# A change to a kernel

A Trainium2 kernel in raw Bass. Each change is traced through the code before it is run; then its result is given, and at the end why.

## The inputs

From the reference program:

~~~python
kernel_name = 'mk_decoder_preln_d4_seqx_r4_38baa7'
~~~

The reference program's inputs, by name, type and shape:

~~~text
x: float32 [16, 128, 256]
ctx_768: float32 [16, 128, 192]
L0_attn_Wq: float32 [256, 256]
L0_attn_bq: float32 [256]
L0_attn_Wk: float32 [256, 256]
L0_attn_bk: float32 [256]
L0_attn_Wv: float32 [256, 256]
L0_attn_bv: float32 [256]
L0_attn_Wo: float32 [256, 256]
L0_attn_bo: float32 [256]
L0_xattn_Wq: float32 [256, 256]
L0_xattn_bq: float32 [256]
L0_xattn_Wk: float32 [192, 256]
L0_xattn_bk: float32 [256]
L0_xattn_Wv: float32 [192, 256]
L0_xattn_bv: float32 [256]
L0_xattn_Wo: float32 [256, 256]
L0_xattn_bo: float32 [256]
L0_xattn_ln_gamma: float32 [256]
L0_xattn_ln_beta: float32 [256]
L0_ffn_Wr: float32 [256, 32]
L0_ffn_br: float32 [32]
L0_ffn_Wg_s: float32 [256, 128]
L0_ffn_bg_s: float32 [128]
L0_ffn_Wu_s: float32 [256, 128]
L0_ffn_bu_s: float32 [128]
L0_ffn_Wd_s: float32 [128, 256]
L0_ffn_bd_s: float32 [256]
L0_ffn_Wg: float32 [32, 256, 128]
L0_ffn_bg: float32 [32, 128]
L0_ffn_Wu: float32 [32, 256, 128]
L0_ffn_bu: float32 [32, 128]
L0_ffn_Wd: float32 [32, 128, 256]
L0_ffn_bd: float32 [32, 256]
L1_attn_W_q: float32 [256, 256]
L1_attn_W_k: float32 [256, 256]
L1_attn_W_v: float32 [256, 256]
L1_attn_W_o: float32 [256, 256]
L1_attn_centers: float32 [16, 64, 16]
L1_attn_log_scales: float32 [16, 64]
L1_attn_amplitudes: float32 [16, 64]
L1_xattn_Wq: float32 [256, 1024]
L1_xattn_Wk: float32 [192, 1024]
L1_xattn_Wv: float32 [192, 1024]
L1_xattn_Wo: float32 [1024, 256]
L1_xattn_bo: float32 [256]
L1_ffn_w_gate: float32 [1024, 256]
L1_ffn_w_up: float32 [1024, 256]
L1_ffn_w_down: float32 [256, 1024]
L2_attn_norm_w: float32 [256]
L2_attn_out_w_blk: float32 [256, 512]
L2_attn_out_b_blk: float32 [256]
L2_attn_f_in_w: float32 [1288, 256]
L2_attn_f_conv_w: float32 [768, 4]
L2_attn_f_conv_b: float32 [768]
L2_attn_f_dt_bias: float32 [8]
L2_attn_f_A_log: float32 [8]
L2_attn_f_D: float32 [8]
L2_attn_f_gnorm_w: float32 [512]
L2_attn_f_out_w: float32 [256, 512]
L2_attn_b_in_w: float32 [1288, 256]
L2_attn_b_conv_w: float32 [768, 4]
L2_attn_b_conv_b: float32 [768]
L2_attn_b_dt_bias: float32 [8]
L2_attn_b_A_log: float32 [8]
L2_attn_b_D: float32 [8]
L2_attn_b_gnorm_w: float32 [512]
L2_attn_b_out_w: float32 [256, 512]
L2_xattn_Wq: float32 [256, 512]
L2_xattn_Wk: float32 [192, 512]
L2_xattn_Wv: float32 [192, 512]
L2_xattn_Wout: float32 [512, 256]
L2_xattn_bout: float32 [256]
L2_ffn_Wg: float32 [256, 8]
L2_ffn_W1: float32 [8, 256, 512]
L2_ffn_W2: float32 [8, 512, 256]
L3_attn_proj_w: float32 [256, 256]
L3_attn_proj_b: float32 [256]
L3_attn_wq: float32 [16, 16, 16]
L3_attn_wk: float32 [16, 16, 16]
L3_xattn_Wq: float32 [256, 512]
L3_xattn_Wk: float32 [192, 512]
L3_xattn_Wv: float32 [192, 512]
L3_xattn_Wo: float32 [512, 256]
L3_xattn_bo: float32 [256]
L3_ffn_W_fc: float32 [1024, 256]
L3_ffn_b_fc: float32 [1024]
L3_ffn_A_fc: float32 [16, 256]
L3_ffn_B_fc: float32 [1024, 16]
L3_ffn_W_proj: float32 [256, 1024]
L3_ffn_b_proj: float32 [256]
L3_ffn_A_proj: float32 [16, 1024]
L3_ffn_B_proj: float32 [256, 16]
~~~

## The kernel

This version passes the check below. Parts that the changes do not touch are left out, as marked.

~~~python
from contextlib import ExitStack, contextmanager
import itertools
from itertools import count
import numpy as np
import concourse.bass as bass
from concourse import mybir
F32 = mybir.dt.float32
BF16 = mybir.dt.bfloat16
I32 = mybir.dt.int32
ALU = mybir.AluOpType
ACT = mybir.ActivationFunctionType
AX = mybir.AxisListType
P = 128
BATCH, SEQ, DIM = 16, 128, 256
KD = DIM // P
CTX = 192
GROUP = 4
GROUPS = BATCH // GROUP
GT = GROUP * SEQ
TOKENS = BATCH * SEQ
PAD = 32
# ... lines 22 to 25 left out
def sl(i, n=P):
    return slice(i * n, (i + 1) * n)
# ... lines 28 to 30 left out
        self.turn = self.count = self.names = self.due = 0
        self.side, self.coming, self.issued, self.mine = "left", [], [0, 0], 1
# ... lines 33 to 36 left out
    k.turn = 1 - k.turn
# ... lines 38 to 134 left out
    for _, _, _, engine, _ in jobs:
# ... lines 136 to 138 left out
    def bank(n):
        rows, columns = jobs[n][:2]
        return k.ps[0:rows, banks[n % B], 0:columns]
    @part.tensor
    def _(pe, s):
        for n, job in enumerate(jobs):
# ... lines 145 to 151 left out
        for n, job in enumerate(jobs):
# ... lines 153 to 158 left out
        for n, job in enumerate(jobs):
# ... lines 160 to 198 left out
def feature_jobs(dst, weights, source, rows, width, bias=None, n0=0):
# ... lines 200 to 205 left out
def token_pairs(k, source, rows, j, weights, columns, bias=None):
# ... lines 207 to 210 left out
def residual_jobs(k, g, source, tiles, weights, bias=None):
    jobs = []
    for j in range(GROUP):
        x = k.x[:, bass.ds(g * GROUP + j, 1), :]
        jobs.append((P, DIM, token_pairs(k, source, [P] * tiles, j, weights, slice(0, DIM), bias), "dve",
                     lambda nc, engine, bank, x=x: nc.vector.tensor_tensor(x, bank.rearrange("p (o d) -> p o d", o=1), x, ALU.add)))
# ... lines 217 to 220 left out
        last = nc.vector.bn_stats(k.stats[:, j, :], source(j))
    link(last)
    for j in range(GROUP):
        last = nc.vector.bn_aggr(k.moments[:, j, :], k.stats[:, j, :])
# ... lines 225 to 230 left out
def norm_part(k, g, dst, banks=(0, 1), all_tokens=None):
    nc = k.nc
    part = Part("norm", "step measured rooted normed turned")
    def source(j):
# ... lines 235 to 273 left out
def sb(k, stack, name, shape, dtype=F32):
    k.names += 1
    return stack.enter_context(k.nc.sbuf_tensor(f"{name}_{k.names}", shape, dtype, side=k.side))
# ... lines 277 to 295 left out
def l0_attn(k):
    nc = k.nc
    n = "L0_attn_"
    HEADS = 4
    with ExitStack() as stack:
# ... lines 301 to 307 left out
        side = sb(k, stack, "side", [P, 2])
# ... lines 309 to 349 left out
        for s_ in slots:
            here = list(jobs_of(s_))
# ... lines 352 to 360 left out
        with phase(k, "attention", names) as (block, s_):
# ... lines 362 to 366 left out
            def job_took(engine, job):
                by, at = taken_by[order[job]]
                engine.wait_ge(s_[f"{by}_took"], at)
            @block.tensor
            def _(pe):
# ... lines 372 to 383 left out
                def make(job):
                    kind, g, i = job
                    at = order[job]
                    if at >= 1:
                        by, done = taken_by[at - 1]
# ... lines 389 to 403 left out
                def turn(b, r):
# ... lines 405 to 428 left out
                for s in slots:
                    jobs = jobs_of(s)
                    coming, here, done = 0 <= s + 1 < BATCH, 0 <= s < BATCH, 0 <= s - 1 < BATCH
# ... lines 432 to 526 left out
            def _(act):
# ... lines 528 to 560 left out
                for s in slots:
                    jobs = jobs_of(s)
                    coming, here = 0 <= s + 1 < BATCH, 0 <= s < BATCH
# ... lines 564 to 596 left out
def cross_attention(k, layer, heads, wo_name, bo_name, kept=None, ternary_ahead=False):
    nc = k.nc
    W = heads * 64
    T = W // P
# ... lines 601 to 603 left out
    with ExitStack() as stack:
# ... lines 605 to 659 left out
        with phase(k, "cross", names) as (block, s_):
# ... lines 661 to 672 left out
            def _(pe):
# ... lines 674 to 733 left out
                def turn(n):
# ... lines 735 to 891 left out
            def _(act):
                def root(g):
                    act.wait_ge(s_["measured"], g + 1)
                    nc.scalar.activation(k.rstd[:, :], k.rstd[:, :], ACT.Sqrt).then_inc(s_["rooted"], 1)
# ... lines 896 to 974 left out
class Kept:
    JOBS = [(kind, g, i) for g in range(GROUPS) for kind in ("keys", "values") for i in range(2)]
    PIECES = 3 * len(JOBS)
    def __init__(self, k, stack, layer, ring):
        nc = k.nc
        self.k, self.layer, self.RING = k, layer, ring
        self.keys, self.values = (nc.dram_tensor(f"{layer}_{m}", (GROUPS, P, 4 * 512), F32, kind="Internal").ap().rearrange(
# ... lines 982 to 997 left out
        job, part = divmod(number, 3)
        kind, g, i = self.JOBS[job]
# ... lines 1000 to 1021 left out
        kind, g, i = self.JOBS[job]
# ... lines 1023 to 1037 left out
def l0_xattn(k):
    nc = k.nc
    n = "L0_xattn_"
    HEADS = 4
    LENGTHS, OUTER, INNER = slice(0, 2 * GROUP), slice(2 * GROUP, 3 * GROUP), slice(3 * GROUP, 4 * GROUP)
    with ExitStack() as stack:
# ... lines 1044 to 1049 left out
        side = sb(k, stack, "side", [P, 2])
# ... lines 1051 to 1060 left out
        square, root, inverse = (sb(k, stack, m, [P, 4 * GROUP]) for m in ("square", "root", "inverse"))
# ... lines 1062 to 1115 left out
        with phase(k, "attention", names) as (block, s_):
            def job_took(engine, job):
                by, at = taken_by[order[job]]
# ... lines 1119 to 1125 left out
            def _(pe):
# ... lines 1127 to 1143 left out
                def make(job):
# ... lines 1145 to 1147 left out
                    if job_before(at) is not None:
                        by, done = taken_by[job_before(at)]
# ... lines 1150 to 1170 left out
                def turn(b, r):
# ... lines 1172 to 1195 left out
                for s in slots:
                    first, second, late = jobs_of(s)
                    coming, here, done = 0 <= s + 1 < BATCH, 0 <= s < BATCH, 0 <= s - 1 < BATCH
# ... lines 1199 to 1358 left out
            def _(act):
# ... lines 1360 to 1388 left out
                for s in slots:
                    first, second, late = jobs_of(s)
                    coming, here = 0 <= s + 1 < BATCH, 0 <= s < BATCH
# ... lines 1392 to 1414 left out
            def _(pool):
# ... lines 1416 to 1445 left out
                for half in range(2):
                    g_.memset(v[half][:, :, :, :, :], 0.0).then_inc(s_["cleared"], 1)
# ... lines 1448 to 1462 left out
def l0_ffn(k):
# ... lines 1464 to 1467 left out
    SIZES = (4, 8, 4)
# ... lines 1469 to 1478 left out
    with ExitStack() as stack:
# ... lines 1480 to 1483 left out
        before = sb(k, stack, "before", [P, P])
# ... lines 1485 to 1490 left out
        rows = sb(k, stack, "rows", [P, BATCH, DIM])
        stats, moments = sb(k, stack, "stats", [P, BATCH, 6]), sb(k, stack, "moments", [P, BATCH, 2])
        rstd = sb(k, stack, "rstd", [P, BATCH])
# ... lines 1494 to 1533 left out
        JOBS = (("x", 0, 0), ("x", 0, 1), ("route", 0), ("rank", 0), ("shift", 0), ("own", 0), ("choose", 0),
# ... lines 1535 to 1542 left out
        TAKER = {"x": "act", "route": "act", "choose": "act", "rank": "dve", "shift": "dve", "own": "dve"}
# ... lines 1544 to 1572 left out
        with phase(k, "experts", names) as (block, s), ExitStack() as more:
            for r in range(4):
                s[f"wrote{r}"] = more.enter_context(nc.semaphore(f"experts_wrote{r}"))
            def job_taken(engine, job):
                by, at = taken(job)
                engine.wait_ge(s[f"{by}_took"], at)
            def job_made(engine, job):
                engine.wait_ge(s["made"], JOBS.index(job) + 1)
# ... lines 1581 to 1604 left out
            def _(pool):
# ... lines 1606 to 1623 left out
                for g in range(2):
                    for r in range(4):
                        pool.wait_ge(s[f"wrote{r}"], 16 * len(range(r, BEGIN[g] + TILES[g], 4)))
                    for t in range(FIRST[g], FIRST[g] + SIZES[g]):
                        if t >= 2:
                            pool.wait_ge(s["combined"], t - 1)
                        for c in range(TOP):
                            pool.wait_ge(s["out_taken"], gather_at(g, TOP * (t - FIRST[g]) + c))
                            nc.gpsimd.indirect_dma_start(rows[:, TOP * (t % 2) + c, :], None, back_dram[g][:, :],
                                                         bass.IndirectOffsetOnAxis(index[:, t, c:c + 1], 0)).then_inc(k.gathered[t % 2], 16)
            @block.tensor
            def _(pe):
# ... lines 1636 to 1678 left out
                def turn(m):
# ... lines 1680 to 1682 left out
                    if m % BATCHED == 0:
# ... lines 1684 to 1686 left out
                        _, values = nc.values_load_multi_w_load_instructions(
# ... lines 1688 to 1711 left out
                def turn_hidden(u):
# ... lines 1713 to 1715 left out
                    nc.tensor.transpose(hidden_bank(u), hidden[:, u % 2, :], k.ident[:, :]).then_inc(s["hidden_turned"], 1)
# ... lines 1717 to 1739 left out
            def _(act):
                def root():
                    act.wait_ge(s["measured"], 1)
                    tiles = slice(GROUP, BATCH)
                    nc.scalar.activation(rstd[:, tiles], rstd[:, tiles], ACT.Sqrt).then_inc(s["rooted"], 1)
                def take_job(job):
# ... lines 1746 to 1748 left out
                    if kind == "x":
                        out, source, function = xT[i][:, job[2], :], bank, ACT.Copy
                    elif kind == "route":
# ... lines 1752 to 1754 left out
                        source, function = bank[:, 0:E * SIZES[i]], ACT.Sigmoid
                    else:
                        if i == 0:
                            act.wait_ge(s["padded"], 1)
                        out, source, function = chosenT[i][0:E + 1, :], bank[0:E + 1, :], ACT.Copy
                    nc.scalar.activation(out, source, function).then_inc(s["act_took"], 1)
                def copy(m):
# ... lines 1762 to 1764 left out
                    nc.scalar.activation(tileT[:, m % 2, :], turned_bank(m), ACT.Copy).then_inc(s["tile_copied"], 1)
# ... lines 1766 to 1785 left out
            def _(dve):
                v = nc.vector
                link = Link(dve, s["step"])
                def norm():
# ... lines 1790 to 1799 left out
                    v.reciprocal(rstd[:, both], rstd[:, both]).then_inc(s["measured"], 1)
                    dve.wait_ge(s["rooted"], 1)
                    for t in tiles:
                        v.tensor_scalar(rows[:, t, :], k.x[:, t, :], moments[:, t, 0:1], rstd[:, t:t + 1], ALU.subtract, ALU.mult).then_inc(s["normed"], 1)
                def split_biases():
# ... lines 1805 to 1810 left out
                    for part in (1, 2):
                        source = biases if part == 1 else bias_rest
# ... lines 1813 to 1818 left out
                def mark(g):
                    T = SIZES[g]
# ... lines 1821 to 1846 left out
                def rank(g):
                    T = SIZES[g]
# ... lines 1849 to 1908 left out
                def combine(t, c):
                    if c == 0:
                        dve.wait_ge(k.gathered[t % 2], 16 * TOP * (t // 2 + 1))
# ... lines 1912 to 1941 left out
def l2_ffn(k):
# ... lines 1943 to 1952 left out
    with ExitStack() as stack:
# ... lines 1954 to 1956 left out
        same, earlier, before, inner, order = (sb(k, stack, m, [P, P]) for m in ("same", "earlier", "before", "inner", "order"))
# ... lines 1958 to 1962 left out
        rows = sb(k, stack, "rows", [P, BATCH, DIM])
        stats, moments = sb(k, stack, "stats", [P, BATCH, 6]), sb(k, stack, "moments", [P, BATCH, 2])
        rstd = sb(k, stack, "rstd", [P, BATCH])
# ... lines 1966 to 2012 left out
        with phase(k, "route", names) as (block, s), ExitStack() as more:
# ... lines 2014 to 2040 left out
            def _(pe):
# ... lines 2042 to 2066 left out
                nc.tensor.transpose(probs_bank, probs[:, :], k.ident[:, :]).then_inc(s["flipped"], 1)
# ... lines 2068 to 2076 left out
                nc.tensor.transpose(chosen_bank, tied[:, :], k.ident[:, :]).then_inc(s["sent"], 1)
# ... lines 2078 to 2086 left out
                def turn(i):
# ... lines 2088 to 2127 left out
            def _(act):
                for job in range(2):
                    kept.take(act, job, kept_banks(job), staging)
                act.wait_ge(s["measured"], 1)
                nc.scalar.activation(rstd[:, :], rstd[:, :], ACT.Sqrt).then_inc(s["rooted"], 1)
                for pair in range(BATCH // 2):
# ... lines 2134 to 2136 left out
                    nc.scalar.activation(xT[:, pair % 2, :, :, :].rearrange("p j a t -> p (j a t)"), norm_bank(pair), ACT.Copy).then_inc(s["copied"], 1)
# ... lines 2138 to 2142 left out
                nc.scalar.activation(probsT[:, :], probs_bank, ACT.Copy).then_inc(s["unflipped"], 1)
# ... lines 2144 to 2151 left out
            def _(dve):
# ... lines 2153 to 2161 left out
                v.reciprocal(rstd[:, :], rstd[:, :]).then_inc(s["measured"], 1)
                dve.wait_ge(s["rooted"], 1)
# ... lines 2164 to 2242 left out
def l3_ffn(k):
# ... lines 2244 to 2249 left out
    with ExitStack() as stack:
# ... lines 2251 to 2262 left out
        rstd = sb(k, stack, "rstd", [P, BATCH])
# ... lines 2264 to 2267 left out
        with phase(k, "feed", names) as (block, s):
# ... lines 2269 to 2276 left out
            def _(pe):
                def turn_peaks(which):
                    pe.wait_ge(s["peaked"], which + 1)
                    nc.tensor.transpose(k.ps[0:1, DOWN[0], 0:P], size[:, which, 0:1], k.ident[:, :]).then_inc(s["turned"], 1)
# ... lines 2281 to 2283 left out
                def turn(g):
# ... lines 2285 to 2352 left out
            def _(dve):
# ... lines 2354 to 2371 left out
                def measure(tiles):
# ... lines 2373 to 2380 left out
                    v.reciprocal(rstd[:, these], rstd[:, these]).then_inc(s["measured"], 1)
                def normalise(g):
                    dve.wait_ge(s["rooted"], min(g, 1) + 1)
# ... lines 2384 to 2417 left out
            def _(act):
                def root(part, tiles):
                    act.wait_ge(s["measured"], part + 1)
                    nc.scalar.activation(rstd[:, tiles], rstd[:, tiles], ACT.Sqrt).then_inc(s["rooted"], 1)
                def take_x(g):
# ... lines 2423 to 2425 left out
                    nc.scalar.activation(xT[g % 2][:, :, :].rearrange("p k t -> p (k t)"),
                                         k.ps[:, TURN[0]:TURN[1] + 1, :].rearrange("p k t -> p (k t)"), ACT.Copy).then_inc(s["x_took"], 1)
# ... lines 2428 to 2433 left out
                root(0, slice(0, GROUP))
                take_x(0)
                landed(k, act)
                for g in range(GROUPS):
                    for m in range(M):
                        gelu(g, m)
                        if g == 0 and m == 4:
                            root(1, slice(GROUP, BATCH))
                    if g + 1 < GROUPS:
                        take_x(g + 1)
def l1_attn(k):
    nc = k.nc
    H, D, C = 16, 16, 64
    PAIRS, T, R = H // 2, 2, 4
    VW, PW = D + 1, 2 * D
    n = "L1_attn_"
    yield []
    with ExitStack() as stack:
# ... lines 2452 to 2454 left out
        wo, d = weights(k, stack, n + "W_o", KD, DIM)
        centers, where = sb(k, stack, "centers", [P, T, P]), sb(k, stack, "where", [P, T, P])
        key_centers, key_where = sb(k, stack, "key_centers", [P, T, P]), sb(k, stack, "key_where", [P, T, P])
        scales, amplitude, shift = (sb(k, stack, m, [P, PAIRS]) for m in ("scales", "amplitude", "shift"))
        key_scales = sb(k, stack, "key_scales", [P, PAIRS, P])
# ... lines 2460 to 2466 stand in the diff
        TOP, LAST = 8, BATCH - GROUP
        expert_rows = sb(k, stack, "expert_rows", [P, 2, TOP, DIM])
        tables = [(centers[:, :, :], k.w[n + "centers"]), (where[:, :, :], k.w[n + "where"]), (scales[:, :], k.w[n + "log_scales"]),
                  (amplitude[:, :], k.w[n + "amplitudes"]), (key_scales[:, :, :], k.w[n + "key_scales"])]
        squares = near_q[:, 0, 0:T * P].rearrange("p (t c) -> p t c", t=T)
        rest = near_k[:, 0:2, :].rearrange("p a (b c) -> p (a b) c", b=R)
        lengths, key_lengths = k.ps[:, 0:R, 0:T], k.ps[:, 0:R, P:P + T * P].rearrange("p r (t c) -> p r t c", t=T)
        def slot_work(g):
            here, there = 0 <= g < GROUPS, 0 <= g + 1 < GROUPS
            work = []
            for i, kind in enumerate(("k", "k", "q", "q")):
                if here:
                    work.append(("round", kind, g, i % 2))
                if i == 2 and 0 <= g - 1:
# ... lines 2481 to 2490 stand in the diff
                work += [(kind, g, t) for t in range(T) for kind in ("sum", "mix")]
            return work
# ... lines 2493 to 2499 stand in the diff
        def bank(job):
            return k.ps[:, 4 + JOBS.index(job) % 4, :]
        names = "tables wq_in wk_in wv_in wo_in squared_centers summed exped_scales prepared cleared measured rooted normed squared made act_took dve_took rounds exped capped step combined"
        with phase(k, "affinity", names) as (block, s):
            def job_made(engine, job):
                engine.wait_ge(s["made"], JOBS.index(job) + 1)
            def job_taken(engine, job):
                for by in takers(job):
                    engine.wait_ge(s[f"{by}_took"], sum(by in takers(j) for j in JOBS[:JOBS.index(job) + 1]))
            def round_done(engine, name, work):
                engine.wait_ge(s[name], R * (ROUNDS.index(work) + 1))
# ... lines 2511 to 2518 left out
            def _(pe):
                def sum_squares():
                    pe.wait_ge(s["squared_centers"], 1)
                    for t in range(T):
                        for r in range(R):
                            rows = sl(r, PAD)
# ... lines 2525 to 2527 left out
                def measure(work):
# ... lines 2529 to 2533 left out
                    if kind == "k":
                        for r in range(R):
                            every = shift_parts[:, R * t + r, :].unsqueeze(1).broadcast_to([P, GROUP, P])
                            nc.tensor.matmul(k.ps[:, r, :], ones[:, :], every, start=True, stop=False)
                    for part in range(2):
                        source = ((kT, k2) if kind == "k" else (qT, q2))[part][g % 2]
                        table = ((key_centers, key_where) if kind == "k" else (centers, where))[part]
                        if kind == "q":
                            for r in range(R):
                                rows = sl(r, PAD)
                                last = nc.tensor.matmul(k.ps[:, r, :], table[rows, t, :], source[rows, t, :], start=part == 0, stop=part == 1)
                        else:
                            for j in range(GROUP):
                                for r in range(R):
                                    rows = sl(r, PAD)
                                    last = nc.tensor.matmul(k.ps[:, r, sl(j)], source[rows, t, sl(j)], table[rows, t, :], start=False,
                                                            stop=part == 1 and j == GROUP - 1)
                    last.then_inc(s["rounds"], 1)
                def make(job):
# ... lines 2553 to 2555 left out
                    if at >= 4:
                        job_taken(pe, JOBS[at - 4])
                    if kind == "x":
                        pe.wait_ge(s["normed"], g + 1)
                        for j in range(GROUP):
                            last = nc.tensor.transpose(out[:, sl(j)], k.normed[:, j, sl(i)], k.ident[:, :])
                    elif kind in "qk":
                        if g == 0 and i == 0:
                            pe.wait_ge(s[f"w{kind}_in"], 16)
                        job_taken(pe, ("x", g, KD - 1))
                        for kt in range(KD):
                            last = nc.tensor.matmul(out, (wq if kind == "q" else wk)[:, kt, sl(i)], xT[:, kt, :], start=kt == 0, stop=kt == KD - 1)
                    elif kind == "v":
                        if g == 0 and i == 0:
                            pe.wait_ge(s["wv_in"], 16)
                        for kt in range(KD):
                            last = nc.tensor.matmul(out[:, 0:DIM], xT[:, kt, sl(i)], wv[:, kt, :], start=kt == 0, stop=kt == KD - 1)
                    elif kind == "pool":
# ... lines 2574 to 2582 stand in the diff
                            pe.wait_ge(s["wo_in"], 16)
                        for t in range(T):
                            last = nc.tensor.matmul(out[:, 0:DIM], oT[:, t, sl(i)], wo[:, t, :], start=t == 0, stop=t == T - 1)
# ... lines 2586 to 2592 stand in the diff
                                last = nc.tensor.matmul(out[sl(r, PAD), sl(j)], table[:, j, R * i + r, :], near_q[:, R * i + r, sl(j)],
                                                        start=True, stop=True)
                    last.then_inc(s["made"], 1)
                for g in SLOTS:
                    for work in slot_work(g):
# ... lines 2598 to 2606 left out
            def _(act):
                def raise_round(work):
                    _, kind, g, t = work
                    act.wait_ge(s["rounds"], ROUNDS.index(work) + 1)
                    if g:
                        job_made(act, ("pool", g - 1, GROUP - 1) if kind == "k" else ("mix", g - 1, T - 1))
                    for b in range(R):
                        p = R * t + b
                        if kind == "k":
                            done = nc.scalar.activation(near_k[:, p, :], k.ps[:, b, :], ACT.Exp)
                        else:
                            done = nc.scalar.activation(near_q[:, p, :], k.ps[:, b, :], ACT.Exp, bias=shift[:, p:p + 1], scale=scales[:, p:p + 1])
                        done.then_inc(s["exped"], 1)
                def take(job):
                    kind, g, i = job
# ... lines 2622 to 2627 stand in the diff
                    act.wait_ge(s["tables"], 16 * len(tables))
                    nc.scalar.activation(scales[:, :], scales[:, :], ACT.Exp, scale=-2.0).then_inc(s["exped_scales"], 1)
                    nc.scalar.activation(key_scales[:, :, :], key_scales[:, :, :], ACT.Exp, scale=-2.0).then_inc(s["exped_scales"], 1)
                for g in SLOTS:
                    for work in slot_work(g):
                        if work[0] == "round":
                            raise_round(work)
                        elif "act" in takers(work):
                            if work[0] == "x" and work[2] == 0:
                                act.wait_ge(s["measured"], work[1] + 1)
                                nc.scalar.activation(k.rstd[:, :], k.rstd[:, :], ACT.Sqrt).then_inc(s["rooted"], 1)
                            take(work)
                        if work == ("x", 0, KD - 1):
                            raise_scales()
            @block.vector
            def _(dve):
                v = nc.vector
                link = Link(dve, s["step"])
                def prepare():
# ... lines 2647 to 2656 left out
                    for t in range(T):
                        for r in range(R):
                            rows = sl(r, PAD)
                            v.tensor_tensor(key_centers[rows, t, :], centers[rows, t, :], key_scales[rows, R * t + r, :], ALU.mult)
                            last = v.tensor_tensor(key_where[rows, t, :], where[rows, t, :], key_scales[rows, R * t + r, :], ALU.mult)
# ... lines 2662 to 2664 left out
                    for t in range(T):
                        half = slice(R * t, R * t + R)
# ... lines 2667 to 2673 left out
                def cap(work):
                    _, kind, g, t = work
                    at = ROUNDS.index(work)
                    for half in range(2):
                        dve.wait_ge(s["exped"], R * at + 2 * half + 2)
                        tile = (near_k if kind == "k" else near_q)[:, R * t + 2 * half:R * t + 2 * half + 2, :]
# ... lines 2680 to 2682 left out
                def measure(g):
# ... lines 2684 to 2689 left out
                    if g:
                        dve.wait_ge(s["rooted"], g)
                    link(v.tensor_scalar(k.rstd[:, :], k.moments[:, :, 1], LN_EPS, None, ALU.add))
                    v.reciprocal(k.rstd[:, :], k.rstd[:, :]).then_inc(s["measured"], 1)
                def norm(g):
                    dve.wait_ge(s["rooted"], g + 1)
                    if g:
                        job_made(dve, ("x", g - 1, KD - 1))
                    for j in range(GROUP):
                        last = v.tensor_scalar(k.normed[:, j, :], row(g, j), k.moments[:, j, 0:1], k.rstd[:, j:j + 1], ALU.subtract, ALU.mult)
                    last.then_inc(s["normed"], 1)
                def take(job):
                    kind, g, i = job
# ... lines 2703 to 2719 stand in the diff
                        link(v.reciprocal(share[:, i, :], share[:, i, :]))
                        last = v.tensor_tensor(oT[:, i, :], source, share[:, i, :], ALU.mult)
                    last.then_inc(s["dve_took"], 1)
                    if kind == "sum":
                        job_taken(dve, job)
                def combine(i, c):
                    t = LAST + i
                    if c == 0:
                        dve.wait_ge(k.gathered[t % 2], 16 * TOP * (t // 2 + 1))
# ... lines 2729 to 2732 left out
                        link(last)
                for g in SLOTS:
                    later = g + 2 if 0 <= g + 2 < GROUPS else None
                    steps = [] if later is None else [norm, measure]
                    for work in slot_work(g):
                        if len(steps) == 2 and work[0] in ("pool", "v", "x"):
                            steps.pop()(later)
                        if len(steps) == 1 and work[0] in ("v", "x"):
                            steps.pop()(later)
                        if work[0] == "round":
                            cap(work)
                            at = ROUNDS.index(work)
                            if at < 2 * GROUP:
                                for c in range(TOP // 2):
                                    combine(at // 2, at % 2 * (TOP // 2) + c)
                            if at == 2 * GROUP - 1:
                                dve.wait_ge(s["combined"], GROUP)
                        elif work[0] == "x" and work == ("x", 0, 0):
                            prepare()
                        elif "dve" in takers(work):
                            if work == ("v", 0, 0):
                                dve.wait_ge(s["cleared"], 4)
                            take(work)
# ... lines 2756 to 2762 stand in the diff
                    kind, g, i = job
                    job_taken(pool, job)
                    rows, found = (qT, q2) if kind == "q" else (kT, k2)
                    nc.gpsimd.tensor_tensor(found[g % 2][:, i, :], rows[g % 2][:, i, :], rows[g % 2][:, i, :], ALU.mult).then_inc(s["squared"], 1)
                    for last in {3: (0, 1), 6: (2,), 7: (3,)}.get(COPIES.index(job), ()):
                        if last >= 2:
                            pool.wait_ge(s["combined"], last - 1)
                        for c in range(TOP):
                            nc.gpsimd.indirect_dma_start(expert_rows[:, last % 2, c, :], None, k.last_rows[:, :],
                                                         bass.IndirectOffsetOnAxis(k.last_index[:, last, c:c + 1], 0)).then_inc(k.gathered[last % 2], 16)
def l1_ffn(k):
# ... lines 2774 to 2781 left out
    with ExitStack() as stack:
# ... lines 2783 to 2790 left out
        rows = [sb(k, stack, "rows", [P, GROUP, INNER]) for _ in range(2)]
# ... lines 2792 to 2811 left out
        def jobs_of(slot):
# ... lines 2813 to 2815 left out
            if slot == 0:
                jobs.append(("spread",))
# ... lines 2818 to 2820 left out
        JOBS = [job for slot in range(-1, GROUPS + 1) for job in jobs_of(slot)]
        TAKER = {"x": "act", "hidden": "act", "spread": "dve", "down": "dve"}
        def bank(job):
            return k.ps[:, 6 + JOBS.index(job) % 2, :]
# ... lines 2825 to 2828 left out
        names = ("late_down late_context step summed_down ternary measured rooted rounded_x made act_took dve_took "
                 "gated upped silued multiplied scaled rounded rounded_last")
        with phase(k, "ternary", names) as (block, s):
            def job_made(engine, job):
                engine.wait_ge(s["made"], JOBS.index(job) + 1)
            def job_taken(engine, job):
                by = TAKER[job[0]]
                engine.wait_ge(s[f"{by}_took"], sum(TAKER[j[0]] == by for j in JOBS[:JOBS.index(job) + 1]))
# ... lines 2837 to 2847 left out
            def _(pe):
                def context(slot):
                    if slot == 0:
                        pe.wait_ge(s["late_context"], 16 * len(kept_tables))
                    for job in kept_in(slot):
                        if job == 4 * slot:
                            first = JOBS.index(jobs_of(slot)[0])
                            for earlier in JOBS[max(0, first - 2):first]:
                                job_taken(pe, earlier)
# ... lines 2857 to 2924 left out
            def _(act):
                def root(g):
                    act.wait_ge(s["measured"], g + 1)
                    nc.scalar.activation(k.rstd[:, :], k.rstd[:, :], ACT.Sqrt).then_inc(s["rooted"], 1)
# ... lines 2929 to 2931 left out
                def take(job):
                    job_made(act, job)
                    source = bank(job).bitcast(BF16).rearrange("p (m t) -> p m t", m=2)
                    if job[0] == "x":
                        nc.scalar.activation(xTb[job[1] % 2][:, :, :], source, ACT.Copy).then_inc(s["act_took"], 1)
                    else:
# ... lines 2938 to 2940 left out
                        nc.scalar.activation(hiddenT[:, 2 * i:2 * i + 2, :], source, ACT.Copy).then_inc(s["act_took"], 1)
# ... lines 2942 to 2963 left out
            def _(dve):
# ... lines 2965 to 2974 left out
                def measure(g):
# ... lines 2976 to 2982 left out
                    v.reciprocal(k.rstd[:, :], k.rstd[:, :]).then_inc(s["measured"], 1)
# ... lines 2984 to 2988 left out
                def norm(g):
                    dve.wait_ge(s["rooted"], g + 1)
# ... lines 2991 to 3010 left out
                def scale(g):
                    here = rows[g % 2]
                    dve.wait_ge(s["multiplied"], UNITS * (g + 1))
                    inverses(here[:, :, :])
                    for j in range(GROUP):
                        last = v.tensor_scalar(here[:, j, :], here[:, j, :], inverse[:, j:j + 1], MAGIC, ALU.mult, ALU.add).then_inc(s["scaled"], 1)
                    if g == GROUPS - 1:
                        dve.wait_ge(s["scaled"], GROUP * GROUPS)
                        v.tensor_scalar(rounded[g % 2][:, :, :], here[:, :, :], MAGIC, 127.0, ALU.subtract, ALU.min).then_inc(s["rounded_last"], 1)
# ... lines 3020 to 3060 left out
def l2_attn(k):
    nc = k.nc
    INNER, STATE, HEADS, WIDTH, TAPS = 512, 128, 8, 64, 4
    M, CH = INNER // P, (INNER + 2 * STATE) // P
    COLS = 2 * INNER + 2 * STATE + HEADS
    JOBS = CH + M
# ... lines 3067 to 3069 left out
    with ExitStack() as stack:
# ... lines 3071 to 3082 left out
        select, ident = sb(k, stack, "select", [6 * HEADS, 2 * HEADS, P], BF16), sb(k, stack, "ident", [P, P], BF16)
# ... lines 3084 to 3086 left out
        with ExitStack() as inner:
# ... lines 3088 to 3105 left out
            def _(dve, s):
# ... lines 3107 to 3117 left out
                v.reciprocal(roots[:, 1, :], roots[:, 1, :]).then_inc(s["measured"], 1)
# ... lines 3119 to 3124 left out
            def _(act, s):
# ... lines 3126 to 3128 left out
                act.wait_ge(s["measured"], 1)
# ... lines 3130 to 3169 left out
        with phase(k, "scan", names) as (block, s):
# ... lines 3171 to 3175 left out
            def _(pe):
# ... lines 3177 to 3239 left out
                def turn(u, j):
# ... lines 3241 to 3315 left out
            def _(act):
# ... lines 3317 to 3329 left out
                def take_pairs(u):
                    act.wait_ge(s["paired"], u + 1)
                    need(act, "weighted", HEADS * u)
                    nc.scalar.activation(pairs[:, :, :].rearrange("p j t -> p (j t)"), k.ps[:, 5 + 9 * u % 2, :], ACT.Copy).then_inc(s["took_pairs"], 1)
# ... lines 3334 to 3347 left out
                for u in range(-2, UNITS + 1):
# ... lines 3349 to 3359 left out
                    if is_unit(u - 1):
                        act.wait_ge(s["meant"], u)
                        nc.scalar.activation(scale[(u - 1) % 2][:, :], scale[(u - 1) % 2][:, :], ACT.Sqrt).then_inc(s["scaled"], 1)
                    g = norm_in(u)
                    if g:
                        act.wait_ge(s["measured"], g)
                        nc.scalar.activation(roots[:, :, :], roots[:, :, :], ACT.Sqrt).then_inc(s["rooted"], 1)
# ... lines 3367 to 3371 left out
                    if rates_in(u) is not None:
                        act.wait_ge(s["turned_thirds"], rates_in(u) + 1)
                        nc.scalar.activation(thirdsT[:, :], k.ps[0:6 * HEADS, 7, 256:512].bitcast(BF16), ACT.Copy).then_inc(s["took_thirds"], 1)
                    if g is not None:
                        for kt in range(KD):
                            act.wait_ge(s["turned_x"], KD * g + kt + 1)
                            nc.scalar.activation(xT[g % 2][:, kt, :], k.ps[:, kt, :], ACT.Copy, scale=norm_w[:, kt:kt + 1]).then_inc(s["took_x"], 1)
# ... lines 3379 to 3408 left out
            def _(dve):
# ... lines 3410 to 3418 left out
                def tap(u, m):
                    dve.wait_ge(s["started"], CH * u + m + 1)
                    source = k.ps[:, 2 + (JOBS * u + m) % 3, :].rearrange("p (j t) -> p j t", j=GROUP)
                    out = conved[u % 2][:, m, :].rearrange("p (j t) -> p j t", j=GROUP)
                    for number in range(TAPS - 1):
                        shift = TAPS - 1 - number
                        early, shifted = slice(0, SEQ - shift), slice(shift, SEQ)
                        here, there = (shifted, early) if way(u) == "f" else (early, shifted)
# ... lines 3427 to 3431 left out
                def measure(g):
# ... lines 3433 to 3443 left out
                    v.reciprocal(roots[:, 1, :], roots[:, 1, :]).then_inc(s["measured"], 1)
# ... lines 3445 to 3501 left out
                    v.scalar_tensor_tensor(y[u % 2][:, m, :], conved[u % 2][:, m, :], small[way(u), "D"][:, m:m + 1],
                                           k.ps[:, 5 + (9 * u + 5 + m) % 2, :], ALU.mult, ALU.add).then_inc(s["skipped"], 1)
# ... lines 3504 to 3538 left out
def l3_attn(k):
    nc = k.nc
    H, D = 16, 16
    QT = TOKENS // P
# ... lines 3543 to 3545 left out
    VW = D + 1
# ... lines 3547 to 3550 left out
    with ExitStack() as stack:
# ... lines 3552 to 3558 left out
        values = sb(k, stack, "values", [P, QT, H, VW])
# ... lines 3560 to 3563 left out
        with ExitStack() as inner:
# ... lines 3565 to 3570 left out
            with phase(k, "split", names) as (block, s):
                @block.sync
                def _(sp):
# ... lines 3574 to 3582 left out
                    for turn in range(2):
                        sp.wait_ge(s[f"stored{turn}"], 16 * 3 * 2 * KD * GROUPS // 2)
# ... lines 3585 to 3587 left out
                def _(pe):
                    def turn(g):
# ... lines 3590 to 3623 left out
                def _(dve):
                    link = Link(dve, s["step"])
                    v = nc.vector
                    def normalise(g):
                        dve.wait_ge(s["rooted"], g + 1)
# ... lines 3629 to 3643 left out
                    def combine(g):
                        dve.wait_ge(k.gathered[2 + g], 16 * GROUP)
# ... lines 3646 to 3665 left out
                def _(act):
                    def root(g):
                        act.wait_ge(s["measured"], g + 1)
                        nc.scalar.activation(k.rstd[:, :], k.rstd[:, :], ACT.Sqrt).then_inc(s["rooted"], 1)
                    def take_x(g):
                        act.wait_ge(s["xturned"], g + 1)
                        nc.scalar.activation(xT[g][:, 0, :], k.ps[:, 0, :], ACT.Copy).then_inc(s["x_act"], 1)
# ... lines 3673 to 3679 left out
                    def split(g, i):
# ... lines 3681 to 3684 left out
                        nc.scalar.activation(parts[g % 2][:, 0, i, :], k.ps[:, 6 + i % 2, :], ACT.Copy).then_inc(s["first"], 1)
                    def second(g, i):
                        act.wait_ge(s["subtracted"], 2 * KD * g + i + 1)
                        nc.scalar.activation(parts[g % 2][:, 1, i, :], left[g % 2][:, i, :], ACT.Copy).then_inc(s["second"], 1)
# ... lines 3689 to 3701 left out
                def _(pool):
                    for r in range(4):
                        pool.wait_ge(k.wrote[r], 16 * len(range(r, k.tiles_back, 4)))
                    for t in range(BATCH):
                        nc.gpsimd.indirect_dma_start(expert_rows[:, t, :], None, k.expert_back[:, :],
                                                     bass.IndirectOffsetOnAxis(k.place_back[:, t:t + 1], 0)).then_inc(k.gathered[2 + t // GROUP], 16)
# ... lines 3708 to 3715 left out
        RING, SPAN, LEAD = 16, 2 * QT, 48
        SB, PB = 3, 4
        HALVES = 2 * H
        TOTAL = HALVES * SPAN
# ... lines 3720 to 3726 left out
        sums, fresh = sb(k, stack, "sums", [P, 4, 2, VW]), sb(k, stack, "fresh", [P, 4, 2, D])
        share = sb(k, stack, "share", [P, 4, 2])
        mixed_bank = k.ps[:, 7, :]
        steps = range(-LEAD, TOTAL + SPAN)
# ... lines 3731 to 3748 left out
        def bank(job):
            return k.ps[:, slot_of[job] % SB, :]
        names = ("loaded0 loaded1 loaded2 pool_step cleared fetched probed maxed peaked parted raised scored read mixed outed "
                 "unturned summed shared added value_made value_took biased")
        with phase(k, "heads", names) as (block, s):
            loaded = [s[f"loaded{i}"] for i in range(3)]
            @block.sync
            def _(sp):
                for h in range(H):
                    if h >= 3:
                        sp.wait_ge(s["scored"], 2 * SPAN * (h - 2))
                    for side, (dst, order) in enumerate(((queries[h % 3], Q_PARTS), (keys[h % 3], K_PARTS))):
                        for block_, part in enumerate(order):
                            row0 = (side * 3 + part) * DIM + h * D
                            sp.dma_start(dst[sl(block_, D), :], parts_dram[row0:row0 + D, :]).then_inc(loaded[h % 3], 16)
# ... lines 3764 to 3995 left out
        rows = sl(h % 8, 16)
# ... lines 3997 to 4011 left out
    for name, source in (("A", "A_log"), ("dt_bias", "dt_bias")):
# ... lines 4013 to 4041 left out
        k.side = ("left", "right")[i % 2]
# ... lines 4043 to 4057 left out
def build(nc, w, out):
    with ExitStack() as stack:
# ... lines 4060 to 4072 left out
        k.gathered = [stack.enter_context(nc.semaphore(f"gathered{r}")) for r in range(6)]
        k.xT = sb(k, stack, "xT", [P, KD, GT])
        k.normed = sb(k, stack, "normed", [P, GROUP, DIM])
        k.ident = sb(k, stack, "ident", [P, P])
# ... lines 4077 to 4079 left out
        k.rstd = sb(k, stack, "rstd", [P, GROUP])
# ... lines 4081 to 4115 left out
    w["side"] = np.tile(np.repeat(np.eye(2, dtype=np.float32), 16, axis=0), (4, 1))
# ... lines 4117 to 4133 left out
~~~

## The check

Each version is built for the chip and then run in the instruction-level simulator with its race detector on. The run must end, and the outputs must be finite and agree with the reference within bounds. A version can fail by a data race, a semaphore race, a deadlock, NaN or inf, wrong values, a read of memory that it has not written, or a refusal by the build. The simulator fills memory that was never written with NaN and refuses most reads of bytes that still belong to an earlier tile.

## Change 1, to the kernel above

~~~diff
--- before.py
+++ after.py
@@ -2460,7 +2460,8 @@
         shift_parts, ones = sb(k, stack, "shift_parts", [P, PAIRS, P], BF16), sb(k, stack, "ones", [P, P], BF16)
         xT = k.xT
         qT, kT, q2, k2 = ([sb(k, stack, m, [P, T, GT]) for _ in range(2)] for m in ("qT", "kT", "q2", "k2"))
-        values = [sb(k, stack, "values", [P, GROUP, H, VW]) for _ in range(2)]
+        values = [sb(k, stack, "values", [P, GROUP, H * VW + PAD - VW]) for _ in range(2)]
+        gathered = sb(k, stack, "gathered", [P, 2, 2 * P])
         near_q, near_k = (sb(k, stack, m, [P, PAIRS, GT]) for m in ("near_q", "near_k"))
         pooled, sums = sb(k, stack, "pooled", [P, GROUP, PAIRS, PW]), sb(k, stack, "sums", [P, GROUP, PAIRS, PW])
         share, oT = sb(k, stack, "share", [P, T, GT]), sb(k, stack, "oT", [P, T, GT])
@@ -2481,10 +2482,13 @@
                     work += [("project", g - 1, j) for j in range(GROUP)]
                 if there:
                     work += [[("q", g + 1, 0)], [("q", g + 1, 1)], [("k", g + 1, 0)], [("k", g + 1, 1)]][i]
-            if here:
-                work += [("pool", g, j) for j in range(GROUP)]
-            if there:
-                work += [("v", g + 1, j) for j in range(GROUP)]
+            for j in range(GROUP + 1):
+                if here and j < GROUP:
+                    work.append(("pool", g, j))
+                if there and j >= 1:
+                    work.append(("v", g + 1, j - 1))
+                if here and j >= 1:
+                    work.append(("turn", g, j - 1))
             if 0 <= g + 2 < GROUPS:
                 work += [("x", g + 2, kt) for kt in range(KD)]
             if here:
@@ -2493,7 +2497,7 @@
         SLOTS = range(-2, GROUPS + 1)
         JOBS = [w for g in SLOTS for w in slot_work(g) if w[0] != "round"]
         ROUNDS = [w for g in SLOTS for w in slot_work(g) if w[0] == "round"]
-        TAKEN_BY = {"x": ("act",), "q": ("act",), "k": ("act",)}
+        TAKEN_BY = {"x": ("act",), "q": ("act",), "k": ("act",), "pool": ("act",)}
         COPIES = [w for w in JOBS if w[0] in "qk"]
         def takers(job):
             return TAKEN_BY.get(job[0], ("dve",))
@@ -2574,9 +2578,16 @@
                         if i == 0:
                             round_done(pe, "capped", ("round", "k", g, T - 1))
                             job_taken(pe, ("v", g, GROUP - 1))
-                        for p in range(PAIRS):
-                            last = nc.tensor.matmul(out[:, sl(p, 2 * VW)], near_k[:, p, sl(i)],
-                                                    values[g % 2][:, i, sl(p, 2), :].rearrange("p h d -> p (h d)"), start=True, stop=True)
+                        for t in range(T):
+                            for side in range(2):
+                                for r in range(R):
+                                    at = (2 * (R * t + r) + side) * VW
+                                    last = nc.tensor.matmul(out[sl(r, PAD), sl(2 * t + side, C)], values[g % 2][:, i, at:at + PAD],
+                                                            near_k[:, R * t + r, P * i + C * side:P * i + C * side + C], start=True, stop=True)
+                    elif kind == "turn":
+                        job_taken(pe, ("pool", g, i))
+                        for t in range(T):
+                            last = nc.tensor.transpose(out[:, sl(t)], gathered[:, i % 2, sl(t)], k.ident[:, :])
                     elif kind == "project":
                         if i == 0:
                             job_taken(pe, ("mix", g, T - 1))
@@ -2586,7 +2597,7 @@
                     else:
                         if kind == "sum" and i == 0:
                             round_done(pe, "capped", ("round", "q", g, T - 1))
-                            job_taken(pe, ("pool", g, GROUP - 1))
+                            job_taken(pe, ("turn", g, GROUP - 1))
                         table = sums if kind == "sum" else pooled
                         for j in range(GROUP):
                             for r in range(R):
@@ -2622,6 +2633,12 @@
                     job_made(act, job)
                     if kind == "x":
                         nc.scalar.activation(xT[:, i, :], bank(job), ACT.Copy).then_inc(s["act_took"], 1)
+                    elif kind == "pool":
+                        if i >= 2:
+                            job_made(act, ("turn", g, i - 2))
+                        elif g:
+                            job_made(act, ("turn", g - 1, i + 2))
+                        nc.scalar.activation(gathered[:, i % 2, :], bank(job)[:, 0:2 * P], ACT.Copy).then_inc(s["act_took"], 1)
                     else:
                         nc.scalar.activation((qT if kind == "q" else kT)[g % 2][:, i, :], bank(job), ACT.Copy).then_inc(s["act_took"], 1)
                 def raise_scales():
@@ -2703,17 +2720,17 @@
                     job_made(dve, job)
                     source = bank(job)
                     if kind == "v":
-                        last = v.tensor_copy(values[g % 2][:, i, :, 0:D], source[:, 0:DIM].rearrange("p (h d) -> p h d", d=D))
+                        last = v.tensor_copy(values[g % 2][:, i, 0:H * VW].rearrange("p (h d) -> p h d", d=VW)[:, :, 0:D],
+                                             source[:, 0:DIM].rearrange("p (h d) -> p h d", d=D))
                     elif kind == "project":
                         last = v.tensor_tensor(row(g, i), source[:, 0:DIM], row(g, i), ALU.add)
-                    elif kind == "pool":
+                    elif kind == "turn":
                         for side in range(2):
                             rows = sl(side, C)
-                            found = source[rows, 0:2 * VW * PAIRS].rearrange("p (a d) -> p a d", d=2 * VW)
+                            found = source[rows, 0:2 * P].rearrange("p (a d) -> p a d", d=PAD)
                             by = amplitude[rows, :].unsqueeze(2).broadcast_to([C, PAIRS, D])
-                            v.tensor_tensor(pooled[rows, i, :, sl(side, D)], found[:, :, VW * side:VW * side + D], by, ALU.mult)
-                            last = v.tensor_tensor(sums[rows, i, :, sl(side, D)],
-                                                   found[:, :, VW * side + D:VW * side + VW].broadcast_to([C, PAIRS, D]), by, ALU.mult)
+                            v.tensor_tensor(pooled[rows, i, :, sl(side, D)], found[:, :, 0:D], by, ALU.mult)
+                            last = v.tensor_tensor(sums[rows, i, :, sl(side, D)], found[:, :, D:VW].broadcast_to([C, PAIRS, D]), by, ALU.mult)
                     elif kind == "sum":
                         last = v.tensor_scalar(share[:, i, :], source, 1e-6, None, ALU.add)
                     else:
@@ -2756,7 +2773,7 @@
             @block.gpsimd
             def _(pool):
                 for t in range(2):
-                    nc.gpsimd.memset(values[t][:, :, :, :], 1.0).then_inc(s["cleared"], 1)
+                    nc.gpsimd.memset(values[t][:, :, :], 1.0).then_inc(s["cleared"], 1)
                 nc.gpsimd.memset(pooled[:, :, :, :], 0.0).then_inc(s["cleared"], 1)
                 nc.gpsimd.memset(sums[:, :, :, :], 0.0).then_inc(s["cleared"], 1)
                 for job in COPIES:
~~~

### Trace

1. The diff, hunk by hunk.
 - Allocation: each `values` buffer goes from [P, GROUP, 16, 17] to [P, 4, 287]; new `gathered` [P, 2, 256], fp32.
 - `slot_work`: pool, v and new "turn" jobs are interleaved by j; `JOBS` indices move, and with them the banks `4 + JOBS.index(job) % 4`.
 - `TAKEN_BY`: "pool" moves from dve to act, so the counts in `act_took` and `dve_took` shift.
 - PE pool: 16 matmuls, values stationary (32 columns), `near_k` moving (64 columns). PE turn: two transposes.
 - PE sum/mix: the wait moves from pool to turn.
 - ACT `take`: copies a pool bank into `gathered[:, i % 2, :]`.
 - DVE `take`: v writes the new layout; turn replaces pool.
 - Pool engine: memset over the 3-D `values`.

2. Are shapes and indices of the new pool matmul in range? `at = (2 * (R * t + r) + side) * VW` is 0 for the first and (2·7+1)·17 = 255 for the last; 255+32 = 287, exactly the row. A middle trip, t=1, r=0, side=1: at = 9·17 = 153, head 9, pair 4. `near_k[:, 4, 128i+64 : 128i+128]` holds tokens × centers of side 1, because the k round writes `k.ps[:, r, sl(j)]` with tokens as the stationary operand. The output has 32 partitions from 32r and columns 64(2t+side), ending at 256. The contraction is 128 rows on both sides. Start partitions 0/32/64/96 are legal column tiles by the Trainium skill's tensor engine page. All operands are fp32 in SBUF and the output is in PSUM. Closed.

3. Are the extra 15 columns written? `memset(values[t][:, :, :], 1.0)` covers all 287, and dve waits `cleared` ≥ 4 before `("v", 0, 0)`. PE waits for `("v", g, GROUP - 1)` taken before pool 0. Column 16 of each head stays 1.0, since v writes only `[:, :, 0:D]`. Closed.

4. Does each start=True clear a neighbour's sum? Each matmul is a complete group on its own; the Trainium skill's PSUM page says that `first_mm` clears bits, not data. Nothing accumulates later, so the values survive.

5. Does the turn put data where dve reads it? Bank row 32r+d, column 128t+64·side+c becomes row 64·side+c, column 128t+32r+d. dve rearranges with d=32, so a = 4t+r = pair, `0:D` is the pooled value and `D:VW` the sum. Rows `sl(side, C)` match. The arithmetic is right.

6. Is `gathered` reused safely? ACT waits turn(g, i-2) made for i ≥ 2, and turn(g-1, i+2) for i < 2 when g > 0: pool(1,0) waits turn(0,2), pool(1,1) waits turn(0,3). Same parity each time. PE's turn waits pool(g,i) taken. No race here. `values[(g+1)%2]` was last read by pool(g-1), which PE finished before the v job that dve waits on. `near_k` still has the wait on pool(g-1, 3) made.

7. Does the new order leave every engine able to advance? Slot g=0 has here and there true. The order after the rounds is, with relative indices:
 0 pool0, 1 pool1, 2 v(1,0), 3 turn0, 4 pool2, 5 v(1,1), 6 turn1, 7 pool3, 8 v(1,2), 9 turn2, 10 v(1,3), 11 turn3, 12 x(2,0), 13 x(2,1).
 PE: `if at >= 4: job_taken(pe, JOBS[at - 4])`.
 - turn0 (3) needs index -1, which is `("k", 1, 1)`, taken by act, plus pool0 taken. Passes.
 - pool2 (4) needs pool0 taken by act. Passes.
 - v(1,1) (5) needs pool1 taken by act. Passes.
 - turn1 (6) needs index 2, v(1,0), taken by dve.
 So PE's progress to pool3 depends on dve finishing v(1,0).

8. What does dve do before taking v(1,0)? In slot 0, `later = 2` and `steps = [norm, measure]`. At pool0, `work[0] in ("pool", "v", "x")` pops measure(2); the test is on the kind, not on the taker, so it still fires. measure(2) waits `rooted` ≥ 2, given by x(0,0) and x(1,0) in slots -2 and -1. At v(1,0), `len(steps) == 1 and work[0] in ("v", "x")` pops norm(2), ahead of `take(work)`. norm(2) begins with `dve.wait_ge(s["rooted"], g + 1)`, that is rooted ≥ 3.

9. Who gives the third `rooted`? ACT, at `work[0] == "x" and work[2] == 0` for x(2,0), index 12 in its in-order walk. Before that, ACT must take pool0 to pool3, since `TAKEN_BY` now names act for pool. Pool2's take waits pool2 made and turn0 made, both reached. Pool3's take opens with `job_made(act, job)`, needing pool3 at index 7, and then turn1 made at index 6. Both lie behind PE's wait on v(1,0) taken.

10. Closing the ring: dve waits in norm(2) for rooted = 3; ACT waits at pool3 for `made`; PE waits at turn1 for `dve_took` to count v(1,0); that increment is `last.then_inc(s["dve_took"], 1)` in dve's take, after norm(2). Can another increment satisfy any of these? `dve_took` comes only from dve's takes, all after norm in program order. `rooted` has one printed source, ACT's Sqrt. `made` counts in PE order. None can. Before the change ACT had no job between k(1,1) and x(2,0), so it could root as soon as measure(2) was done; that independence is gone.

11. Do earlier slots stall? Slot -2 has only x(0): dve runs measure(0) and norm(0) at the x job, ACT roots at the same job. Slot -1 has no pool: at v(0,0) dve runs measure(1) and norm(1); ACT has only q and k of group 0 before x(1,0), and PE made those ahead of v. They pass, so slot 0 is reached.

12. Remaining places. Growth per partition is 2·4·15·4 = 480 B for `values` plus 2048 B for `gathered`; the total cannot be formed from the printed lines. The `COPIES` filter `w[0] in "qk"` excludes "turn". sum waits turn(g, 3), which dve takes after writing pooled and sums. Nothing else turns up.

13. Weighing: layout, transposition, initialisation and buffer reuse all close. The fault is the three-way wait ring of step 10, in the first slot that has both pool and v jobs and a group two ahead. It does not depend on timing. The forecast is a deadlock in the affinity phase, slot 0, with PE at turn(0,1), ACT at pool(0,3) and dve in norm(2).

Verdict before the run: it deadlocks (chance of passing: 3 in 100).

### Result

The version deadlocked.

~~~text
DeadlockException: Deadlock detected!
simulate(): machine quiescent with 13 timeline(s) still parked — deadlock:
  Core 0: PE waits for DVE, DVE waits for ACT, ACT waits for PE.
  Core 0: PE is stuck at I-19527 (EventSemaphore, just before kernel.py:2590): affinity6_dve_took (Sem244) is 4 and must be >= 5. DVE I-20885 (TensorCopy, kernel.py:2723) would add 1, but comes 5 instructions after I-20879, where DVE is stuck; 59 more instructions would add to it.
  Core 0: DVE is stuck at I-20879 (EventSemaphore, just before kernel.py:2716): affinity6_rooted (Sem239) is 2 and must be >= 3. ACT I-20587 (Activation, kernel.py:2655) would add 1, but comes
~~~

## Trying a fix

Steps 7 to 10 found this ring: PE before line 2590 has `dve_took` 4, the four v jobs of group 0, and needs the fifth from `("v", 1, 0)`; DVE before line 2716, in `norm(2)`, has `rooted` 2 and needs 3. ACT's own line is cut from the message.

~~~diff
--- before.py
+++ after.py
@@ -2755,5 +2755,5 @@
                         if len(steps) == 2 and work[0] in ("pool", "v", "x"):
                             steps.pop()(later)
-                        if len(steps) == 1 and work[0] in ("v", "x"):
+                        if len(steps) == 1 and work[0] == "x":
                             steps.pop()(later)
                         if work[0] == "round":
~~~

DVE now takes every v and turn job of the slot before `norm(later)`, so PE reaches pool 3 and ACT reaches its Sqrt; measure still comes earlier. PE's x job still waits for `normed`, which DVE gives on reaching x. Slots -2 and -1 also run through. No count or space total changes. The remaining risk is a fault behind the deadlock, in the 32-column matmuls or a left-out line; it looks small. Chance of passing: 88 in 100.

The patched version passed the check.

The run confirms that the ring is gone and that no second fault lay behind it in the simulator; the patched version was not run on a chip. The patch cures the fault and keeps the whole change. It gives up an overlap: in slots -1 to 1, `norm(later)` now follows all v and turn jobs, though slot -1 had no ring. ACT's Sqrt, moved ahead of its pool takes, looks like another place to mend.

## Why change 1 failed

The rule is in the code: each engine's program reaches its waits in program order, so a job's result must not depend on anything that stands behind a wait for that result. Before the change DVE took the pool jobs, and ACT's root needed only measure(2), which DVE runs ahead of norm(2). A chip executing these unsatisfiable waits would hang too; the Trainium skill's page on debugging hangs names such waits as a cause.

The trace in hindsight. Step 10 decided it, on the job order of step 7, the place of norm in step 8 and ACT's walk in step 9. The result confirms the ring of steps 8 to 10 and, for step 11, that slots -2 and -1 pass. ACT's exact place, `("pool", 0, 3)`, follows from the code, since the message is cut before it. The patched version passes with the lines of steps 2 to 6 untouched, which bears out their findings on layout, initialisation and the reuse of `gathered`. The space total that step 12 could not form also proved to fit, since the version built and ran.

To carry over. When jobs are interleaved and one kind moves to another engine, walk each engine's list in order and check that no side duty, such as the square root tied to a later job, now stands behind a job that needs its result.
